# A change to a kernel

A Trainium2 kernel in raw Bass. Each change is traced through the code before it is run; then its result is given, and at the end why.

## The inputs

The reference program's inputs, by name, type and shape:

~~~text
x: float32 [8, 112, 256]
ctx_1024: float32 [8, 375, 256]
condB_tau: float32 [8]
fside_BxS2_0: float32 [8, 375]
condB_pt: float32 [8]
_lenS2: int32 [8]
L0_xcond_Wq: float32 [256, 256]
L0_xcond_bq: float32 [256]
L0_xcond_Wk: float32 [256, 256]
L0_xcond_bk: float32 [256]
L0_xcond_Wv: float32 [256, 256]
L0_xcond_bv: float32 [256]
L0_xcond_Wo: float32 [256, 256]
L0_xcond_bo: float32 [256]
L0_ffn_w1: float32 [1024, 256]
L0_ffn_conv_w: float32 [1024, 1, 3]
L0_ffn_conv_b: float32 [1024]
L0_ffn_w2: float32 [256, 1024]
L1_xcond_W_a: float32 [256, 256]
L1_xcond_W_c: float32 [256, 512]
L1_ffn_W1: float32 [8, 256, 1024]
L1_ffn_b1: float32 [8, 1024]
L1_ffn_W2: float32 [8, 1024, 256]
L1_ffn_b2: float32 [8, 256]
L1_ffn_Wr: float32 [256, 8]
L1_ffn_br: float32 [8]
~~~

## The kernel

This version passes the check below. Parts that the changes do not touch are left out, as marked.

~~~python
import concourse.bass as bass
from concourse import mybir
from contextlib import ExitStack, nullcontext
def pixart_block(nc, A, out):
    fp32 = mybir.dt.float32
    bf16 = mybir.dt.bfloat16
    i32 = mybir.dt.int32
    ALU = mybir.AluOpType
    ACT = mybir.ActivationFunctionType
    X = mybir.AxisListType.X
    B, T, D = A["x"].shape
    L = A["ctx_1024"].shape[1]
    NH, DK = 16, 16
    KT = 3
    LT = L // KT
    DC = D // 128
    HM = NH // DC
    HG = 4
    NG = NH // HG
    F0 = A["L0_ffn_w1"].shape[0]
# ... lines 21 to 27 stand in the diff
    TERMS = [(0, 0), (0, 1), (0, 2), (1, 0), (1, 1), (2, 0)]
    KS = 16 * len(TERMS)
    KD = KS + 3
    KX = KD + 3
    MAGIC = 12582912.0
    EPS = 1e-5
    QMAX = 127.0
    ctx = ExitStack()
    with ctx:
        def sb(name, shape, dt=fp32):
            return ctx.enter_context(nc.sbuf_tensor(name, shape, dt))
        def sem(name):
            return ctx.enter_context(nc.semaphore(name))
        def dram(name, shape, dt=fp32):
            return nc.dram_tensor(name, shape, dt).ap()
        d_k = [dram(f"d_k{i}", [DC, 3, 128, L], bf16) for i in range(2)]
        d_q = [dram(f"d_q{i}", [DC, 3, 128, T], bf16) for i in range(2)]
        d_nm = [dram(f"d_nm{i}", [3 * NH, T], bf16) for i in range(2)]
        d_delta = dram("d_delta", [B, 3, L], bf16)
        d_mask = dram("d_mask", [B, 3 * L])
        d_x3 = dram("d_x3", [B, T, D])
        d_xn3 = dram("d_xn3", [B, T, D])
        d_eb = dram("d_eb", [3, NE, FB], bf16)
        XW = 2 * D + 2
        d_xs = dram("d_xs", [NB * 128, XW])
        EW = DC * F1 + M1 * D
        W = sb("W", [128, NE, EW])
        late = W[:, :, :].rearrange("p e n -> p (e n)")
        LATE0 = 3 * EW
        taken = [LATE0]
        def carve(words):
            a = taken[0]
            taken[0] += words
            assert taken[0] <= (NE - 1) * EW
            return late[:, a:a + words]
        kst = [carve(NH * L // 2).bitcast(bf16).rearrange("p (h l) -> p h l", h=NH) for _ in range(2)]
        qst = [carve(NH * T // 2).bitcast(bf16).rearrange("p (h t) -> p h t", h=NH) for _ in range(2)]
        pexp = [carve(KT * HG * T).rearrange("p (k n) -> p k n", k=KT) for _ in range(2)]
        vaug = [carve(KT * NH * 32).rearrange("p (k h c) -> p k h c", k=KT, h=NH) for _ in range(2)]
        kf = carve(DC * L).rearrange("p (m l) -> p m l", m=DC)
        kr = carve(DC * L).rearrange("p (m l) -> p m l", m=DC)
        kt3 = carve(3 * DC * L // 2).bitcast(bf16).rearrange("p (m t l) -> p m t l", t=3, m=DC)
        st3 = W[:, NE - 1, :]
        nat_qkv = st3[:, 0:3 * 512].rearrange("p (w m d) -> p w m d", w=3, m=DC)
        nat_o = st3[:, 1536:2048].rearrange("p (m d) -> p m d", m=DC)
        nat_c = st3[:, 2048:3072].rearrange("p (m d) -> p m d", m=DC)
        nat_f = [W[:, 2, i * 2048:(i + 1) * 2048] for i in range(2)]
# ... lines 75 to 84 stand in the diff
        w1T = sb("w1T", [128, DC, F0], bf16)
        w2T = sb("w2T", [128, M0, D], bf16)
        bq = sb("bq", [128, DC])
        bk4 = sb("bk4", [128, DC])
        bv = sb("bv", [128, DC])
        bo_b = sb("bo_b", [T, D])
        br_b = sb("br_b", [T, NE])
        cw = sb("cw", [128, M0, 3])
        cb = sb("cb", [128, M0])
        idf = sb("idf", [128, 128])
        idb = sb("idb", [128, 128], bf16)
# ... lines 96 to 101 stand in the diff
        prep8 = spare[:, 0:12 * L].bitcast(fp32).rearrange("p (k l) -> p k l", k=6)
        prepb = spare[:, 12 * L:15 * L].rearrange("p (k l) -> p k l", k=3)
        prepi = sb("prepi", [B, 1], i32)
        prepc = sb("prepc", [B, 5])
        HOLD = 12752
        hold = sb("hold", [128, HOLD])
        used = [0]
        def hb(rows, *dims, dt=fp32):
            n = 1
            for d in dims:
                n *= d
            words = n if dt == fp32 else (n + 1) // 2
            a = used[0]
            used[0] += words
            assert used[0] <= HOLD, used[0]
            v = hold[0:rows, a:a + words]
            if dt != fp32:
                v = v.bitcast(dt)
            if len(dims) == 2:
                v = v.rearrange("p (a b) -> p a b", a=dims[0])
            if len(dims) == 3:
                v = v.rearrange("p (a b c) -> p a b c", a=dims[0], b=dims[1])
            return v
        cx = hb(LT, KT, D)
        xn0 = hb(T, D)
# ... lines 127 to 146 left out
        zero = hb(128, D + 1)
        x3 = zero[0:T, 0:D]
        xm = hb(T, D)
        ebn = hold[0:NE, used[0]:used[0] + FB]
        msk = hb(T, 3, L)
        al = hb(T, L)
        alT = hb(LT, KT, T)
        xn2T = hb(128, DC, T)
        tT = hb(128, DC, T)
        cT = hb(128, DC, T)
        thx = hb(T, D)
        scr = hb(T, L)
        big = W[:, NE - 1, :]
        hs = big[:, 0:M0 * (T + 2)].rearrange("p (m t) -> p m t", m=M0)
        yc = big[:, 1024:1024 + M0 * T].rearrange("p (m t) -> p m t", m=M0)
        th = big[:, 2048:2048 + M0 * T].rearrange("p (m t) -> p m t", m=M0)
        hq = big[:, 3072:3072 + M0 * T // 2].bitcast(bf16).rearrange("p (m t) -> p m t", m=M0)
        stB = big[:, 1920:1920 + T]
        dg = big[0:T, 2944:2944 + T]
        used[0] = 0
        xall = hb(T, B, XW)
        w8 = hb(T, B, NE)
        thr, cmp1 = (hb(128, NE, NB - NE + 1) for _ in range(2))
        jix = hb(128, NB, NE - 1)
        earlier = hb(128, NE, NE)
# ... lines 172 to 179 stand in the diff
        oh, m_d3, m_e3, base = (hb(T, B, NE) for _ in range(4))
        ohb = hb(T, B, NE, dt=bf16)
        cmp2 = hb(128, NB, NE - 1)
        cmp3 = hb(128, NE, NE)
        nblk, bs = (hb(128, NE) for _ in range(2))
        ebj = hb(128, NB + 1)
        ebi = hb(1, NB + 1).bitcast(i32)
        sel = hb(3 * NE, NB)
        rid = hb(128, 4)
        tid = hb(128, 4).bitcast(i32)
        selx = w1T[0:3 * NE, :, :].rearrange("p k f -> p (k f)")[:, 0:NB * 128].rearrange("p (j c) -> p j c", j=NB)
        ebt = w2T[0:3 * NE, :, :].rearrange("p m d -> p (m d)")[:, 0:FB]
        lgall = sb("lgall", [T, B, NE])
        tau = sb("tau", [128, B])
        mx = sb("mx", [T, NH])
        rs = sb("rs", [T, NH])
        nr = sb("nr", [T, NH])
        nm = sb("nm", [T, 3, NH], bf16)
        nmT = sb("nmT", [3 * NH, T], bf16)
        bst = sb("bst", [T, 4, 6])
        mv = sb("mv", [T, 4, 2])
        ve = sb("ve", [T, 4])
        rstd = sb("rstd", [T, 4])
        tiny = sb("tiny", [T, 16])
        brow = kf[0:1].rearrange("o m l -> o (m l)")[:, 0:2 * D].rearrange("o (w d) -> o w d", w=2)
        bperm = kr[0:1].rearrange("o m l -> o (m l)")[:, 0:2 * D].rearrange("o (w d) -> o w d", w=2)
        mi = sb("mi", [T, B], i32)
        m_g = sb("m_g", [T, 8, B])
        tri = sb("tri", [T, T], bf16)[:, :]
        ps = ctx.enter_context(nc.psum_tensor("ps", [128, 8, 512], fp32))
        pS = [ps[:, i, :] for i in range(3)]
        pU = ps[:, 3, :]
        pO = ps[:, 4, :]
        pAB = ps[:, 5:7, :]
        pC = ps[:, 7, :]
        pCb = pC.bitcast(bf16)
        pOb = pO.bitcast(bf16)
        alT_ps = sem("alT_ps")
        alT_sb = sem("alT_sb")
        al_ready = sem("al_ready")
# ... lines 220 to 225 stand in the diff
        bo_made = sem("bo_made")
        wscl_made = sem("wscl_made")
        win_loaded = sem("win_loaded")
        tr_w = sem("tr_w")
        qkvT_sb = sem("qkvT_sb")
        qkv_loaded = sem("qkv_loaded")
        mask_written = sem("mask_written")
        mask_made = sem("mask_made")
        f_loaded = sem("f_loaded")
        eb_step = sem("eb_step")
        delta_written = sem("delta_written")
        delta_made = sem("delta_made")
        co_loaded = sem("co_loaded")
        bk4_made = sem("bk4_made")
        bperm_made = sem("bperm_made")
        c_ps = sem("c_ps")
        c_sb = sem("c_sb")
        cnt_ps = sem("cnt_ps")
        const_loaded = sem("const_loaded")
        cxT_ps = sem("cxT_ps")
        cxT_sb = sem("cxT_sb")
        cx_loaded = sem("cx_loaded")
        cxt_loaded = sem("cxt_loaded")
        dg2_ps = sem("dg2_ps")
        dg2_ready = sem("dg2_ready")
        dve_step = sem("dve_step")
        e_ready = sem("e_ready")
        eb_loaded = sem("eb_loaded")
        eb_made = sem("eb_made")
        eb_written = sem("eb_written")
        ebt_loaded = sem("ebt_loaded")
        exp_done = sem("exp_done")
        f_ps = sem("f_ps")
        g_made = sem("g_made")
# ... lines 260 to 267 stand in the diff
        idents = sem("idents")
        iota_made = sem("iota_made")
        k_evac = sem("k_evac")
        k_ps = sem("k_ps")
        k_written = sem("k_written")
        kh_made = sem("kh_made")
        km_made = sem("km_made")
        kr_made = sem("kr_made")
        kst_loaded = sem("kst_loaded")
        kt3_ready = sem("kt3_ready")
        lg_ready = sem("lg_ready")
        m_d = sem("m_d")
        m_e = sem("m_e")
        m_iota = sem("m_iota")
        m_oh = sem("m_oh")
        m_slots = sem("m_slots")
        msk_loaded = sem("msk_loaded")
        mx_done = sem("mx_done")
        mx_loaded = sem("mx_loaded")
        nmT_ps = sem("nmT_ps")
        nmT_sb = sem("nmT_sb")
        nm_loaded = sem("nm_loaded")
        nm_ready = sem("nm_ready")
        nm_written = sem("nm_written")
        o_evac = sem("o_evac")
# ... lines 293 to 323 left out
        w_loaded = sem("w_loaded")
# ... lines 325 to 344 left out
        xn3_stored = sem("xn3_stored")
# ... lines 346 to 348 left out
        y_ps = sem("y_ps")
# ... lines 350 to 359 left out
        def blocks(eng):
            return eng.value_load(ebi[0:1, NB:NB + 1], min_val=SURE, max_val=NB)
# ... lines 362 to 369 left out
        def _(sp):
            def rows(b):
                if b >= 1:
                    sp.wait_ge(cxT_ps, b)
                sp.dma_start(cx[:, :, :], A["ctx_1024"][b].rearrange("(k p) d -> p k d", p=LT)).then_inc(cx_loaded, 16)
# ... lines 375 to 378 left out
                sp.dma_start(x0[b % 2][:, :], A["x"][b]).then_inc(x_loaded, 16)
# ... lines 380 to 397 left out
            def p_stackq(b):
# ... lines 399 to 402 left out
                for r, (tq, _) in enumerate(TERMS):
# ... lines 404 to 412 left out
            def u_cx(b):
                if b >= 1:
                    sp.wait_ge(c_ps, b)
                sp.dma_start(cx_t[:, :, :], A["ctx_1024"][b].rearrange("(k p) d -> p k d", p=LT)).then_inc(cxt_loaded, 16)
# ... lines 417 to 424 left out
            def store(b):
# ... lines 426 to 428 left out
                sp.dma_start(d_xn3[b], xm[:, :]).then_inc(xn3_stored, 16)
# ... lines 430 to 448 left out
            sp.dma_start(prep8[:, 0, :], A["fside_BxS2_0"]).then_inc(prep_loaded, 16)
            for i, n in ((1, "Wk"), (0, "Wq"), (2, "Wv")):
                sp.dma_start(nat_qkv[:, i], A[f"L0_xcond_{n}"].rearrange("(m p) d -> p m d", p=128)).then_inc(qkv_loaded, 16)
            rows(0)
            sp.dma_start(prepc[:, 0:1], A["condB_pt"].unsqueeze(1)).then_inc(win_loaded, 16)
            sp.dma_start(prepi[:, :], A["_lenS2"].unsqueeze(1)).then_inc(win_loaded, 16)
            sp.dma_start(nat_f[0].rearrange("p (m d) -> p m d", m=M0), A["L0_ffn_w1"].rearrange("(m p) d -> p m d", p=128)).then_inc(f_loaded, 16)
            sp.dma_start(nat_f[1].rearrange("p (m d) -> p m d", m=DC), A["L0_ffn_w2"].rearrange("(m p) d -> p m d", p=128)).then_inc(f_loaded, 16)
            sp.dma_start(nat_o, A["L0_xcond_Wo"].rearrange("(m p) d -> p m d", p=128)).then_inc(co_loaded, 16)
            sp.dma_start(nat_c, A["L1_xcond_W_c"].rearrange("(m p) d -> p m d", p=128)).then_inc(co_loaded, 16)
# ... lines 459 to 474 left out
            sp.dma_start(ebt, d_eb.rearrange("t e f -> (t e) f")).then_inc(ebt_loaded, 16)
            sp.wait_ge(x3_stored, 16 * (B - 1))
            sp.wait_ge(xn3_stored, 16 * (B - 1))
# ... lines 478 to 482 left out
            sp.wait_ge(xn3_stored, 16 * B)
# ... lines 484 to 493 left out
        def _(pe):
            def mm(o, l, r, start, stop):
                return pe.matmul(o, lhsT=l, rhs=r, start=start, stop=stop, skip_group_check=True)
            def tr(o, i, ident):
                n = i.shape[0]
                return pe.transpose(o, i, ident[0:n, 0:n])
            pe.wait_ge(idents, 1)
            pe.wait_ge(qkv_loaded, 16 * 3)
            for w in (1, 0, 2):
                for m in range(DC):
                    for k in range(DC):
                        a = (k * DC + m) * 128
                        last = tr(ps[:, w, a:a + 128], nat_qkv[:, w, m, k * 128:k * 128 + 128], idf)
                last.then_inc(tr_qkv, 1)
            pe.wait_ge(bperm_made, 1)
            for w in range(2):
                for m in range(DC):
                    last = mm(pO[:, 2 * w + m:2 * w + m + 1], bperm[0:1, w, 128 * m:128 * m + 128], onesf[0:1, 0:1],
# ... lines 512 to 514 left out
            def w_sum(b):
                if b == 0:
                    pe.wait_ge(wsum_made, 2)
                    mm(pU[:, 0:2], onesf[:, :], wsum[:, :], True, True).then_inc(prep_ps, 1)
            @batch
            def w_bo(b):
                if b == 0:
                    pe.wait_ge(const_loaded, 16 * 8)
                    pe.wait_ge(w_evac, 7)
                    for k in range(DC):
                        last = mm(pU[0:T, 0:D], bv[:, k:k + 1].to_broadcast([128, T]), WoT[:, k, :], k == 0, k == DC - 1)
                    last.then_inc(prep_ps, 1)
            @batch
            def w_tr(b, n):
                if b == 0:
# ... lines 530 to 541 left out
                    for m in range(DC):
                        if n < 2:
                            for k in range(2):
                                last = tr(bank[:, k * D + m * 128:k * D + m * 128 + 128],
                                          nat_c[:, m, (2 * n + k) * 128:(2 * n + k) * 128 + 128], idf)
                        elif n == 2:
                            for k in range(DC):
                                last = tr(bank[:, k * D + m * 128:k * D + m * 128 + 128], nat_o[:, m, k * 128:k * 128 + 128], idf)
                        elif n < 5:
                            for t in range(m * M0 // 2, (m + 1) * M0 // 2):
                                a = t * D + (n - 3) * 128
                                last = tr(bankb[:, t * 128:t * 128 + 128], qw_b[0][:, a:a + 128], idb)
                        else:
                            for t in range(4):
                                a = m * F0 + (4 * (n - 5) + t) * 128
                                last = tr(bankb[:, t * D + m * 128:t * D + m * 128 + 128], qw_b[1][:, a:a + 128], idb)
                    last.then_inc(tr_w, 1)
            @batch
            def p_cxT(b):
# ... lines 561 to 568 left out
                for k in range(DC):
                    for t in range(KT):
                        last = tr(pAB[:, k, LT * t:LT * t + LT], cx[:, t, 128 * k:128 * k + 128], idf)
                last.then_inc(cxT_ps, 1)
                pe.wait_ge(xn0_ready, b + 1)
                for k in range(DC):
                    last = tr(pAB[:, k, 384:384 + T], xn0[:, 128 * k:128 * k + 128], idf)
                last.then_inc(xn0T_ps, 1)
            @batch
            def p_k(b):
                pe.wait_ge(cxT_sb, b + 1)
                pe.wait_ge(xn0T_sb, b + 1)
                for m in range(DC):
                    for k in range(DC):
                        last = mm(pAB[:, m, 0:L], WkT[:, k, m, :], cxT[b % 3][:, k, :], k == 0, k == DC - 1)
                last.then_inc(k_ps, 1)
            @batch
            def p_vq(b):
                pe.wait_ge(k_evac, b + 1)
                for t in range(KT):
                    for k in range(DC):
                        last = mm(pAB[0:LT, t // 2, (t % 2) * D:(t % 2) * D + D], cxT[b % 3][:, k, LT * t:LT * t + LT],
                                  WvT[:, k, :], k == 0, k == DC - 1)
                last.then_inc(v_ps, 1)
                for m in range(DC):
                    for k in range(DC):
                        last = mm(pAB[:, 1, D + T * m:D + T * m + T], WqT[:, k, m, :], xn0T[:, k, :], k == 0, k == DC - 1)
                last.then_inc(q_ps, 1)
            @batch
            def a_scores(b, h):
# ... lines 599 to 605 left out
                mm(pS[h % 3][0:T, 0:L], qst[b % 2][0:KD, h, :], kst[b % 2][0:KD, h, :], True, True).then_inc(s_ps, 1)
            @batch
            def a_max(b):
# ... lines 609 to 611 left out
                tr(pOb[0:3 * NH, 0:T], nm[:, :, :].rearrange("p t h -> p (t h)"), idb).then_inc(nmT_ps, 1)
            @batch
            def a_scoresT(b, g):
                if g == 0:
                    pe.wait_ge(nm_loaded, 16 * (b + 1))
                for t in range(KT):
# ... lines 618 to 620 left out
                    for j in range(HG):
                        last = mm(pS[n % 3][0:LT, T * j:T * j + T], kst[b % 2][0:KX, HG * g + j, LT * t:LT * t + LT],
# ... lines 623 to 625 left out
            def a_pv(b, g):
# ... lines 627 to 630 left out
                for t in range(KT):
                    for j in range(HG):
                        last = mm(pO[32 * j:32 * j + 32, T * g:T * g + T], vaug[b % 2][0:LT, t, HG * g + j, :],
# ... lines 634 to 636 left out
            def t_oT(b):
# ... lines 638 to 642 left out
                for g in range(NG):
                    last = tr(pC[0:T, 128 * g:128 * g + 128], osb[:, T * g:T * g + T], idf)
                last.then_inc(oT_ps, 1)
            @batch
            def t_onT(b):
                pe.wait_ge(on_ready, b + 1)
                for k in range(DC):
                    last = tr(pC[:, T * k:T * k + T], on[:, 128 * k:128 * k + 128], idf)
                last.then_inc(onT_ps, 1)
            @batch
            def t_oproj(b):
                pe.wait_ge(onT_sb, b + 1)
                for k in range(DC):
                    last = mm(pC[0:T, 0:D], onT[:, k, :], WoT[:, k, :], k == 0, k == DC - 1)
                last.then_inc(oproj_ps, 1)
            @batch
            def t_xqT(b):
                pe.wait_ge(xq_ready, b + 1)
                for k in range(DC):
                    tr(pCb[:, T * k:T * k + T], xq[:, 128 * k:128 * k + 128], idb)
                mm(pC[:, 128:128 + T], onesf[0:T, :], dg[:, :], True, True).then_inc(xqT_ps, 1)
            @batch
            def t_h(b, half):
# ... lines 666 to 668 left out
                for m in range(M0 // 2):
                    for k in range(DC):
                        f = (half * M0 // 2 + m) * 128
                        last = mm(pC[:, T * m:T * m + T], w1T[:, k, f:f + 128], xqT[:, k, :], k == 0, k == DC - 1)
                last.then_inc(h_ps, 1)
            @batch
            def t_amcT(b):
                pe.wait_ge(amc_ready, b + 1)
                tr(pC[0:T, 0:128], amc[:, :], idf).then_inc(amcT_ps, 1)
            @batch
            def t_dg2(b):
                pe.wait_ge(dg2_ready, b + 1)
                mm(pC[:, 128:128 + T], onesf[0:T, :], dg[:, :], True, True).then_inc(dg2_ps, 1)
            @batch
            def t_down(b):
                pe.wait_ge(hq_ready, b + 1)
                for m in range(M0):
                    last = mm(pC[0:T, 0:D], hq[:, m, :], w2T[:, m, :], m == 0, m == M0 - 1)
                last.then_inc(f_ps, 1)
            @batch
            def u_xn2T(b):
# ... lines 690 to 694 left out
                for k in range(DC):
                    last = tr(pU[:, T * k:T * k + T], xm[:, 128 * k:128 * k + 128], idf)
                last.then_inc(xn2T_ps, 1)
            @batch
            def u_t(b):
# ... lines 700 to 702 left out
                for m in range(DC):
                    for k in range(DC):
                        last = mm(pU[:, T * m:T * m + T], Wa[:, k, 128 * m:128 * m + 128], xn2T[:, k, :], k == 0, k == DC - 1)
                last.then_inc(t_ps, 1)
            @batch
            def u_sc(b):
                pe.wait_ge(t_sb, b + 1)
                for k in range(DC):
                    last = mm(pU[0:T, 0:L], tT[:, k, :], cxT[b % 3][:, k, :], k == 0, k == DC - 1)
                last.then_inc(sc_ps, 1)
            @batch
            def u_alT(b):
                pe.wait_ge(al_ready, b + 1)
                for t in range(KT):
                    last = tr(pU[0:LT, T * t:T * t + T], al[:, LT * t:LT * t + LT], idf)
                last.then_inc(alT_ps, 1)
            @batch
            def u_c(b):
                pe.wait_ge(alT_sb, b + 1)
                pe.wait_ge(cxt_loaded, 16 * (b + 1))
                for m in range(DC):
                    for t in range(KT):
                        last = mm(pU[:, T * m:T * m + T], cx_t[:, t, 128 * m:128 * m + 128], alT[:, t, :], t == 0, t == KT - 1)
                last.then_inc(c_ps, 1)
            @batch
            def u_wc(b):
                pe.wait_ge(c_sb, b + 1)
                for k in range(2 * DC):
                    last = mm(pU[0:T, 0:D], cT[:, k, :] if k < DC else xn2T[:, k - DC, :], WcT[:, k, :],
# ... lines 732 to 734 left out
            def u_router(b):
                pe.wait_ge(xn3_ready, b + 1)
                pe.wait_ge(thx_ready, b + 1)
                for k in range(DC):
                    last = tr(pU[:, T * k:T * k + T], xm[:, 128 * k:128 * k + 128], idf)
                last.then_inc(xn3T_ps, 1)
                pe.wait_ge(xn3T_sb, b + 1)
                for k in range(DC):
                    last = mm(pU[0:T, 256:256 + NE], cT[:, k, :], Wr[:, k, :], k == 0, k == DC - 1)
# ... lines 744 to 786 left out
                a_scoresT(i - 1, 1)
                a_pv(i - 1, 0)
                a_scoresT(i - 1, 2)
                t_dg2(i - 2)
                a_pv(i - 1, 1)
                w_tr(i, 2)
                u_router(i - 3)
                w_tr(i, 3)
                w_tr(i, 4)
            pe.wait_ge(filled, 1)
            pe.wait_ge(m_oh, 1)
            pe.wait_ge(x2_ready, B)
            mm(pC[0:T, 0:B * NE], tri[0:T, 0:T], ohb.rearrange("t b e -> t (b e)"), True, False)
            for b in range(B - 1):
                n = B - 1 - b
                mm(pC[0:T, (b + 1) * NE:B * NE], onesb[0:T, 0:T], ohb[:, b:b + 1, :].to_broadcast([T, n, NE]), False, n == 1)
            for b in range(B):
                last = mm(pC[:, B * NE:B * NE + NE], onesb[0:T, :], ohb[:, b, :], b == 0, b == B - 1)
            last.then_inc(cnt_ps, 1)
            pe.wait_ge(m_slots, 1)
            def e_xT(j):
                pe.wait_ge(xs_loaded[j % 4], 16 * (j // 4 + 1))
                if j >= 1:
                    pe.wait_ge(xT_sb, j)
                for k in range(DC):
# ... lines 812 to 844 stand in the diff
                return pe.value_load(ebi[0:1, j:j + 1], min_val=0, max_val=NE - 1)
            e_xT(0)
            pe.wait_ge(sel_ready, 1)
            pe.wait_ge(ebt_loaded, 16)
            pe.wait_ge(w_loaded, 16 * 2 * NE)
            total = blocks(pe)
            e_up(0)
            e_xT(1)
            for j in range(NB):
                if j + 1 < NB:
                    with filled_block(pe, total, j + 1):
                        e_up(j + 1)
# ... lines 857 to 863 stand in the diff
            def copy(dst, src):
                return act.activation(dst, src, ACT.Copy)
            def load_expert(e):
                act.dma_start(W[:, e, 0:DC * F1].rearrange("p (k f) -> p k f", k=DC),
# ... lines 868 to 875 stand in the diff
                act.wait_ge(tr_qkv, n + 1)
                for k in range(DC):
                    last = copy(dst[:, k, :, :].rearrange("p m (d h) -> p m d h", h=HM),
                                ps[:, w, k * D:k * D + D].rearrange("p (m h d) -> p m d h", m=DC, h=HM))
                last.then_inc(qkvT_sb, 1)
            act.wait_ge(tr_qkv, 3)
            copy(WvT[:, :, :].rearrange("p k d -> p (k d)"), ps[:, 2, :]).then_inc(qkvT_sb, 1)
            act.dma_start(tau[:, :], A["condB_tau"].partition_broadcast(128)).then_inc(const_loaded, 16)
            act.dma_start(bv[:, :], A["L0_xcond_bv"].rearrange("(k p) -> p k", p=128),
                          allow_slow_non_contiguous=True).then_inc(const_loaded, 16)
            act.dma_start(bo_b[:, :], A["L0_xcond_bo"].partition_broadcast(T)).then_inc(const_loaded, 16)
            act.dma_start(br_b[:, :], A["L1_ffn_br"].partition_broadcast(T)).then_inc(const_loaded, 16)
            act.dma_start(cw[:, :, :], A["L0_ffn_conv_w"].rearrange("(m p) o j -> p m (o j)", p=128)).then_inc(const_loaded, 16)
            act.dma_start(cb[:, :], A["L0_ffn_conv_b"].rearrange("(m p) -> p m", p=128),
# ... lines 890 to 895 stand in the diff
                    act.wait_ge(mask_made, 1)
                    act.activation(prep8[:, 5, :], prep8[:, 2, :], ACT.Exp, scale=-1.0 / 128.0).then_inc(gauss_made, 1)
            @batch
            def w_sb(b, n):
                if b == 0:
                    act.wait_ge(tr_w, n + 1)
                    bank = (pC, pU)[n % 2]
                    if n < 2:
                        dst = WcT[:, 2 * n:2 * n + 2, :].rearrange("p k d -> p (k d)")
                    elif n == 2:
                        dst = WoT[:, :, :].rearrange("p k d -> p (k d)")
                    elif n < 5:
                        dst = w1T[:, n - 3, :]
                    else:
                        dst = w2T[:, 4 * (n - 5):4 * (n - 5) + 4, :].rearrange("p m d -> p (m d)")
                    copy(dst, bank if n < 3 else bank.bitcast(bf16)).then_inc(w_evac, 1)
            @batch
            def w_early(b):
                if b < 3:
                    if b == 0:
                        act.wait_ge(w_evac, 7)
                        act.wait_ge(eb_written, 16)
                    load_expert(b)
            @batch
            def w_late(b):
# ... lines 921 to 931 left out
            def p_cxT(b):
# ... lines 933 to 936 left out
                copy(cxT[b % 3][:, :, :], pAB[:, :, 0:L]).then_inc(cxT_sb, 1)
                if b >= 1:
                    act.wait_ge(q_ps, b)
                copy(xn0T[:, :, :], pAB[:, :, 384:384 + T]).then_inc(xn0T_sb, 1)
            @batch
            def p_kf(b):
# ... lines 943 to 947 left out
                for m in range(DC):
                    last = act.activation(kf[:, m, :], pAB[:, m, 0:L], ACT.Identity, bias=bk4[:, m:m + 1], scale=0.25)
# ... lines 950 to 959 left out
            def p_v(b):
# ... lines 961 to 966 left out
                for t in range(KT):
                    last = copy(vaug[b % 2][0:LT, t, :, 0:DK],
                                pAB[0:LT, t // 2, (t % 2) * D:(t % 2) * D + D].rearrange("p (h c) -> p h c", c=DK))
# ... lines 970 to 989 left out
            def t_osb(b):
# ... lines 991 to 993 left out
                copy(osb[:, :], pO[:, 0:HG * T]).then_inc(o_evac, 1)
# ... lines 995 to 1010 left out
            def t_center(b, half):
# ... lines 1012 to 1016 left out
                for m in range(half * M0 // 2, (half + 1) * M0 // 2):
                    last = act.activation(yc[:, m, :], hs[:, m, 1:1 + T], ACT.Identity, bias=cb[:, m:m + 1], scale=cw[:, m, 1:2])
                last.then_inc(yc_done, 1)
            @batch
            def t_tanh(b, half):
# ... lines 1022 to 1024 left out
                ms = slice(half * M0 // 2, (half + 1) * M0 // 2)
# ... lines 1026 to 1039 left out
            def u_e(b):
# ... lines 1041 to 1043 left out
                act.activation(al[:, :], scr, ACT.Exp, bias=tiny[:, 8:9], accum_out=tiny[:, 9:10]).then_inc(e_ready, 1)
# ... lines 1045 to 1075 left out
                w_early(i - 2)
                w_late(i - 2)
                p_cxT(i)
                u_e(i - 3)
                p_kf(i)
                p_km(i)
                t_xqT(i - 2)
                u_alT(i - 3)
                w_gauss(i)
                t_center(i - 2, 0)
                t_center(i - 2, 1)
                u_c(i - 3)
                t_tanh(i - 2, 0)
                t_tanh(i - 2, 1)
                u_thx(i - 3)
                a_exp(i - 1, 0)
                a_exp(i - 1, 1)
                p_v(i)
                p_qh(i)
                w_sb(i, 0)
                u_router(i - 3)
                p_qm(i)
                a_exp(i - 1, 2)
                a_exp(i - 1, 3)
                w_sb(i, 1)
                u_xn2T(i - 2)
# ... lines 1102 to 1116 stand in the diff
            pool.memset(idb[:, :], 0.0)
            pool.memset(onesf[:, :], 1.0)
            pool.memset(onesb[:, :], 1.0)
            pool.memset(tri, 1.0)
            pool.memset(expo[:, :], -0.5).then_inc(ones_made, 1)
            pool.iota(prep8[:, 1, :], [[1, L]], base=0, channel_multiplier=0, allow_small_or_imprecise_dtypes=True)\
                .then_inc(iota_made, 1)
            pool.wait_ge(ones_made, 1)
            for m in (idf, idb):
                last = pool.affine_select(out=m[:, :], in_=m[:, :], compare_op=ALU.not_equal, fill=1.0, base=0,
                                          pattern=[[-1, 128]], channel_multiplier=1)
            last.then_inc(idents, 1)
            pool.affine_select(out=tri, in_=tri, compare_op=ALU.is_gt, fill=0.0, base=0,
                               pattern=[[1, T]], channel_multiplier=-1).then_inc(filled, 1)
            @batch
            def w_fill(b, n):
                if b == 0:
                    pool.wait_ge(filled, n)
                    if n == 1:
                        pool.wait_ge(ln_rstd[0], 1)
                        for i in range(2):
                            pool.memset(kst[i][96:128, :, :], 1.0)
                            last = pool.memset(qst[i][96:128, :, :], 1.0)
                    if n == 2:
                        for i in range(2):
                            last = pool.memset(vaug[i][:, :, :, :], 1.0)
                    if n == 3:
                        last = pool.memset(zero, 0.0)
                    last.then_inc(filled, 1)
                    pool.wait_ge(filled, n + 1)
            @batch
# ... lines 1148 to 1154 stand in the diff
                        pool.tensor_tensor(ebn, ebn, eb3[:, 0, :], ALU.subtract).then_inc(eb_step, 1)
                    if n == 2:
                        pool.wait_ge(eb_step, 2)
                        pool.tensor_copy(eb3[:, 1, :], ebn).then_inc(eb_step, 1)
                    if n == 3:
                        pool.wait_ge(eb_step, 3)
                        pool.tensor_tensor(eb3[:, 2, :], ebn, eb3[:, 1, :], ALU.subtract).then_inc(eb_made, 1)
            @batch
            def rstd_of(b, which):
                pool.wait_ge(ln_in[which], b + 1)
                pool.tensor_tensor(rstd[:, which:which + 1], ve[:, which:which + 1], expo[0:T, :], ALU.pow)\
                    .then_inc(ln_rstd[which], 1)
            @batch
            def p_kr(b):
                pool.wait_ge(kh_made, b + 1)
                if b >= 1:
                    pool.wait_ge(km_made, b)
                pool.tensor_tensor(kr, kf, kt3[:, :, 0, :], ALU.subtract).then_inc(kr_made, 1)
            @batch
            def p_kl(b):
                pool.wait_ge(km_made, b + 1)
                pool.tensor_tensor(kt3[:, :, 2, :], kr, kt3[:, :, 1, :], ALU.subtract).then_inc(kt3_ready, 1)
            @batch
            def p_qr(b):
                pool.wait_ge(qh_made, b + 1)
# ... lines 1180 to 1229 left out
            for b in range(B):
                pool.indirect_dma_start(d_xs, bass.IndirectOffsetOnAxis(ap=mi[:, b:b + 1], axis=0), xall[:, b, :], None)\
# ... lines 1232 to 1234 left out
            for j in range(NB):
                with filled_block(pool, total, j):
                    pool.wait_ge(y_sb, j + 1)
                    pool.indirect_dma_start(out.rearrange("b t d -> (b t) d"),
                                            bass.IndirectOffsetOnAxis(ap=tid[:, j % 4:j % 4 + 1], axis=0),
# ... lines 1240 to 1243 left out
        def _(dve):
# ... lines 1245 to 1263 left out
            dve.tensor_copy(bq[:, :], pO[:, 0:2])
            ts(bk4[:, :], pO[:, 2:4], 0.25, None, ALU.mult, ALU.bypass).then_inc(bk4_made, 1)
# ... lines 1266 to 1321 left out
            def p_q(b):
# ... lines 1323 to 1327 left out
                for m in range(DC):
                    last = ts(qf[:, m, :], pAB[:, 1, D + T * m:D + T * m + T], bq[:, m:m + 1], tau[:, b:b + 1],
# ... lines 1330 to 1374 left out
            def t_xq(b):
# ... lines 1376 to 1386 left out
                ts(dg[:, :], idf[0:T, 0:T], tiny[:, 1:2], None, ALU.mult, ALU.bypass).then_inc(xq_ready, 1)
# ... lines 1388 to 1410 left out
            def t_silu(b, half):
                dve.wait_ge(th_ready, 2 * b + half + 1)
                ms = slice(half * M0 // 2, (half + 1) * M0 // 2)
# ... lines 1414 to 1422 left out
            def t_q2(b):
# ... lines 1424 to 1426 left out
                ts(dg[:, :], idf[0:T, 0:T], tiny[:, 10:11], None, ALU.mult, ALU.bypass).then_inc(dg2_ready, 1)
# ... lines 1428 to 1446 left out
            def u_ln(b):
                if b >= 1:
                    dve.wait_ge(xn3T_ps, b)
                    dve.wait_ge(xn3_stored, 16 * b)
# ... lines 1451 to 1536 left out
            step(dve.tensor_reduce(m_g[:, 0, :], lgall[:, :, :], X, ALU.max))
            step(tt(oh, lgall[:, :, :], bc(m_g[:, 0, :]), ALU.is_equal))
            step(tt(oh, oh, w8, ALU.mult))
            step(dve.tensor_reduce(m_g[:, 1, :], oh, X, ALU.max))
            step(tt(oh, oh, bc(m_g[:, 1, :]), ALU.is_equal))
            dve.tensor_copy(ohb, oh).then_inc(m_oh, 1)
            tt(m_d3, lgall[:, :, :], bc(m_g[:, 0, :]), ALU.subtract).then_inc(m_d, 1)
            dve.wait_ge(cnt_ps, 1)
            step(tt(cmp1, pC[:, B * NE:B * NE + NE].unsqueeze(2).to_broadcast([128, NE, NB - NE + 1]), thr, ALU.is_gt))
            step(dve.tensor_reduce(nblk, cmp1, X, ALU.add))
            step(tt(cmp3, earlier, nblk.unsqueeze(1).to_broadcast([128, NE, NE]), ALU.mult))
            step(dve.tensor_reduce(bs, cmp3, X, ALU.add))
            step(dve.scalar_tensor_tensor(base, bs[0:T, :].unsqueeze(1).to_broadcast([T, B, NE]), 128.0,
                                          pC[0:T, 0:B * NE].rearrange("p (b e) -> p b e", e=NE), ALU.mult, ALU.add))
            step(tt(base, base, oh, ALU.mult))
            step(dve.tensor_reduce(m_g[:, 4, :], base, X, ALU.add))
            step(dve.tensor_copy(mi[:, :], m_g[:, 4, :]))
            dve.wait_ge(m_e, 1)
            step(dve.tensor_reduce(m_g[:, 2, :], m_e3, X, ALU.add))
            dve.reciprocal(xall[:, :, XW - 2], m_g[:, 2, :]).then_inc(m_slots, 1)
            step(tt(cmp2, jix, bs[:, 1:NE].unsqueeze(1).to_broadcast([128, NB, NE - 1]), ALU.is_ge))
            tt(ebj[:, NB:NB + 1], bs[:, NE - 1:NE], nblk[:, NE - 1:NE], ALU.add)
            step(dve.tensor_reduce(ebj[:, 0:NB], cmp2, X, ALU.add))
            dve.tensor_copy(ebi[:, :], ebj[0:1, :])
            step(ts(sel, ebj[0:3 * NE, 0:NB], erow, None, ALU.is_equal, ALU.bypass))
            dve.tensor_copy(selx, sel.unsqueeze(2).to_broadcast([3 * NE, NB, 128])).then_inc(sel_ready, 1)
# ... lines 1563 to 1581 stand in the diff
                    dve.wait_ge(y_stored, 16 * (j - 1))
# ... lines 1583 to 1602 stand in the diff
    import concourse.bacc as _bacc
    from concourse import mybir as _mybir
    from concourse.bass_utils import run_bass_kernel_spmd as _run
    nc = _bacc.Bacc("TRN2", target_bir_lowering=False, num_devices=1)
    arrays, aps = {}, {}
    for name in _INS:
# ... lines 1609 to 1614 stand in the diff
    return r.results[0]["out_x"]
~~~

## The check

Each version is built for the chip and then run in the instruction-level simulator with its race detector on. The run must end, and the outputs must be finite and agree with the reference within bounds. A version can fail by a data race, a semaphore race, a deadlock, NaN or inf, wrong values, a read of memory that it has not written, or a refusal by the build. The simulator fills memory that was never written with NaN and refuses most reads of bytes that still belong to an earlier tile.

## Change 1, to the kernel above

~~~diff
--- before.py
+++ after.py
@@ -21,7 +21,7 @@
     M0 = F0 // 128
     NE, _, F1 = A["L1_ffn_W1"].shape
     M1 = F1 // 128
-    FB = F1 + D
+    FB = D
     NT = B * T
     NB = NT // 128 + NE - 1
     SURE = -(-NT // 128)
@@ -75,10 +75,9 @@
         qw_a = [W[:, 1, i * 2048:(i + 1) * 2048] for i in range(2)]
         qw_b = [W[:, 0, i * 1024:(i + 1) * 1024].bitcast(bf16) for i in range(2)]
         eb3 = W[0:NE, 0, 2048:2048 + 3 * FB // 2].bitcast(bf16).rearrange("e (t f) -> e t f", t=3)
-        WqT = sb("WqT", [128, DC, DC, 128])
-        WkT = sb("WkT", [128, DC, DC, 128])
-        WvT = sb("WvT", [128, DC, D])
-        WoT = sb("WoT", [128, DC, D])
+        proj = sb("proj", [128, DC * F1])
+        WqT, WkT = (proj[:, i * 512:(i + 1) * 512].rearrange("p (k m d) -> p k m d", k=DC, m=DC) for i in range(2))
+        WvT, WoT = (proj[:, i * 512:(i + 1) * 512].rearrange("p (k d) -> p k d", k=DC) for i in (2, 3))
         WcT = sb("WcT", [128, 2 * DC, D])
         Wa = sb("Wa", [128, DC, D])
         Wr = sb("Wr", [128, DC, NE])
@@ -96,6 +95,7 @@
         onesf = sb("onesf", [128, 128])
         onesb = sb("onesb", [128, 128], bf16)
         expo = sb("expo", [128, 1])
+        b1T = sb("b1T", [128, NE * M1])
         wsum = sb("wsum", [128, 2])
         wscl = sb("wscl", [128, 2, 2])
         spare = kst[1][0:B].rearrange("p h l -> p (h l)")
@@ -172,8 +172,8 @@
         ecol = hb(3 * NE, 1)
         erow = hb(3 * NE, 1)
         assert used[0] <= FREE
-        hx = hb(128, 2, F1)
         hxT = hb(128, 2, M1, 128)
+        w1st = [hb(128, DC * F1), proj[:, :]]
         xsb = hb(128, 4, XW)
         xsT = hb(128, 2, DC, 128)
         ysb = hb(128, 2, D)
@@ -220,6 +220,8 @@
         amcT_ps = sem("amcT_ps")
         amc_ready = sem("amc_ready")
         bias_loaded = sem("bias_loaded")
+        b1_loaded = sem("b1_loaded")
+        w1_staged = sem("w1_staged")
         qr_made = sem("qr_made")
         qm_made = sem("qm_made")
         qh_made = sem("qh_made")
@@ -260,8 +262,6 @@
         gauss_made = sem("gauss_made")
         gelu_done = sem("gelu_done")
         h1_ps = sem("h1_ps")
-        hT_ps = sem("hT_ps")
-        hT_sb = sem("hT_sb")
         h_evac = sem("h_evac")
         h_ps = sem("h_ps")
         hq_ready = sem("hq_ready")
@@ -812,33 +812,22 @@
                     last = tr(pC[:, 128 * k:128 * k + 128], xsb[:, j % 4, 128 * k:128 * k + 128], idf)
                 last.then_inc(xT_ps, 1)
             def e_up(j):
-                e = expert(j)
                 pe.wait_ge(xT_sb, j + 1)
+                pe.wait_ge(w1_staged, j + 1)
                 if j >= 2:
-                    pe.wait_ge(gelu_done, 2 * (j - 1))
-                for n in range(F1 // 512):
-                    o = ps[:, 2 * (j % 2) + n, :]
-                    mm(o, selx[:, j, :], ebt[:, 512 * n:512 * n + 512], True, False)
+                    pe.wait_ge(gelu_done, M1 * (j - 1))
+                for f in range(M1):
+                    o = ps[:, 2 * (j % 2) + f // 4, 128 * (f % 4):128 * (f % 4) + 128]
                     for k in range(DC):
-                        last = mm(o, xsT[:, j % 2, k, :], late[:, bass.ds(e * EW + k * F1 + 512 * n, 512)], False, k == DC - 1)
+                        last = mm(o, w1st[j % 2][:, k * F1 + 128 * f:k * F1 + 128 * f + 128], xsT[:, j % 2, k, :], k == 0, k == DC - 1)
                     last.then_inc(h1_ps, 1)
-            def e_hT(j):
-                for n in range(2):
-                    pe.wait_ge(gelu_done, 2 * j + n + 1)
-                    if j >= 1:
-                        pe.wait_ge(hT_sb, 2 * (j - 1) + n + 1)
-                    for f in range(M1 // 2):
-                        g = n * M1 // 2 + f
-                        last = tr(pAB[:, n, 128 * f:128 * f + 128], hx[:, j % 2, 128 * g:128 * g + 128], idf)
-                    last.then_inc(hT_ps, 1)
             def e_down(j):
                 e = expert(j)
                 if j >= 1:
                     pe.wait_ge(y_sb, j)
-                mm(pO[:, 0:D], selx[:, j, :], ebt[:, F1:FB], True, False)
+                mm(pO[:, 0:D], selx[:, j, :], ebt, True, False)
                 for f in range(M1):
-                    if f % 4 == 0:
-                        pe.wait_ge(hT_sb, 2 * j + f // 4 + 1)
+                    pe.wait_ge(gelu_done, M1 * j + f + 1)
                     last = mm(pO[:, 0:D], hxT[:, j % 2, f, :], late[:, bass.ds(e * EW + DC * F1 + f * D, D)], False, f == M1 - 1)
                 last.then_inc(y_ps, 1)
             def expert(j):
@@ -857,7 +846,6 @@
                         if j + 2 < NB:
                             e_xT(j + 2)
                 with filled_block(pe, total, j):
-                    e_hT(j)
                     e_down(j)
         @block.scalar
         def _(act):
@@ -868,8 +856,7 @@
                               A["L1_ffn_W1"][e].rearrange("(k p) f -> p k f", p=128)).then_inc(w_loaded, 16)
                 act.dma_start(W[:, e, DC * F1:EW].rearrange("p (m d) -> p m d", m=M1),
                               A["L1_ffn_W2"][e].rearrange("(m p) d -> p m d", p=128)).then_inc(w_loaded, 16)
-            for i, (n, cols) in enumerate((("L1_ffn_b1", slice(0, F1)), ("L1_ffn_b2", slice(F1, FB)))):
-                act.dma_start(ebn[:, cols], A[n]).then_inc(eb_loaded, 16)
+            act.dma_start(ebn, A["L1_ffn_b2"]).then_inc(eb_loaded, 16)
             act.dma_start(brow[0:1, 0], A["L0_xcond_bq"].unsqueeze(0)).then_inc(bias_loaded, 16)
             act.dma_start(brow[0:1, 1], A["L0_xcond_bk"].unsqueeze(0)).then_inc(bias_loaded, 16)
             for n, (w, dst) in enumerate(((1, WkT), (0, WqT))):
@@ -890,6 +877,7 @@
                           allow_slow_non_contiguous=True).then_inc(const_loaded, 16)
             act.dma_start(Wa[:, :, :], A["L1_xcond_W_a"].rearrange("(m p) d -> p m d", p=128)).then_inc(const_loaded, 16)
             act.dma_start(Wr[:, :, :], A["L1_ffn_Wr"].rearrange("(m p) d -> p m d", p=128)).then_inc(const_loaded, 16)
+            act.dma_start(b1T[:, :], A["L1_ffn_b1T"]).then_inc(b1_loaded, 16)
             @batch
             def w_gauss(b):
                 if b == 0:
@@ -1102,15 +1090,18 @@
             act.wait_ge(m_d, 1)
             act.activation(m_e3, m_d3, ACT.Exp).then_inc(m_e, 1)
             act.wait_ge(sel_ready, 1)
+            act.wait_ge(b1_loaded, 16)
             total = blocks(act)
             for j in range(NB):
                 with filled_block(act, total, j):
-                    for n in range(2):
-                        act.wait_ge(h1_ps, 2 * j + n + 1)
-                        if j >= 2:
-                            act.wait_ge(hT_ps, 2 * (j - 2) + n + 1)
-                        act.activation(hx[:, j % 2, 512 * n:512 * n + 512], ps[:, 2 * (j % 2) + n, :], ACT.Gelu)\
-                           .then_inc(gelu_done, 1)
+                    e = act.value_load(ebi[0:1, j:j + 1], min_val=0, max_val=NE - 1)
+                    if j >= 2:
+                        act.wait_ge(y_ps, j - 1)
+                    for f in range(M1):
+                        if f % 4 == 0:
+                            act.wait_ge(h1_ps, M1 * j + f + 4)
+                        act.activation(hxT[:, j % 2, f, :], ps[:, 2 * (j % 2) + f // 4, 128 * (f % 4):128 * (f % 4) + 128],
+                                       ACT.Gelu, bias=b1T[:, bass.ds(e * M1 + f, 1)]).then_inc(gelu_done, 1)
         @block.gpsimd
         def _(pool):
             pool.memset(idf[:, :], 0.0)
@@ -1148,7 +1139,7 @@
             def w_eb(b, n):
                 if b == 0:
                     if n == 0:
-                        pool.wait_ge(eb_loaded, 32)
+                        pool.wait_ge(eb_loaded, 16)
                         pool.tensor_copy(eb3[:, 0, :], ebn).then_inc(eb_step, 1)
                     if n == 1:
                         pool.wait_ge(eb_step, 1)
@@ -1563,19 +1554,17 @@
             def e_xT(j):
                 dve.wait_ge(xT_ps, j + 1)
                 if j >= 2:
-                    dve.wait_ge(h1_ps, 2 * (j - 1))
+                    dve.wait_ge(h1_ps, M1 * (j - 1))
                 dve.tensor_copy(xsT[:, j % 2], pC[:, 0:D].rearrange("p (k t) -> p k t", k=DC)).then_inc(xT_sb, 1)
+            def e_stage(j):
+                e = dve.value_load(ebi[0:1, j:j + 1], min_val=0, max_val=NE - 1)
+                if j >= 2:
+                    dve.wait_ge(h1_ps, M1 * (j - 1))
+                dve.tensor_copy(w1st[j % 2], late[:, bass.ds(e * EW, DC * F1)]).then_inc(w1_staged, 1)
             def e_tokens(j):
                 dve.wait_ge(xs_loaded[j % 4], 16 * (j // 4 + 1))
                 step(ts(rid[:, j % 4:j % 4 + 1], xsb[:, j % 4, XW - 1:XW], -1.0, float(NT), ALU.mult, ALU.add))
                 dve.tensor_copy(tid[:, j % 4:j % 4 + 1], rid[:, j % 4:j % 4 + 1])
-            def e_hT(j):
-                for n in range(2):
-                    dve.wait_ge(hT_ps, 2 * j + n + 1)
-                    if j >= 2:
-                        dve.wait_ge(y_ps, j - 1)
-                    dve.tensor_copy(hxT[:, j % 2, 4 * n:4 * n + 4, :].rearrange("p f t -> p (f t)"), pAB[:, n, :])\
-                       .then_inc(hT_sb, 1)
             def e_y(j):
                 dve.wait_ge(y_ps, j + 1)
                 if j >= 2:
@@ -1583,20 +1572,24 @@
                 dve.scalar_tensor_tensor(ysb[:, j % 2, :], pO[:, 0:D], xsb[:, j % 4, XW - 2:XW - 1], xsb[:, j % 4, D:2 * D],
                                          ALU.mult, ALU.add).then_inc(y_sb, 1)
             dve.wait_ge(sel_ready, 1)
+            dve.wait_ge(w_loaded, 16 * 2 * NE)
+            dve.wait_ge(xn3_stored, 16 * B)
+            e_stage(0)
+            e_stage(1)
             e_xT(0)
             e_xT(1)
             total = blocks(dve)
             for j in range(NB):
                 if j + 2 < NB:
                     with filled_block(dve, total, j + 1):
+                        e_stage(j + 2)
                         e_xT(j + 2)
                 with filled_block(dve, total, j):
                     e_tokens(j)
-                    e_hT(j)
                     e_y(j)
 _INS = ['x', 'ctx_1024', 'condB_tau', 'fside_BxS2_0', 'condB_pt', '_lenS2', 'L0_xcond_Wq', 'L0_xcond_bq', 'L0_xcond_Wk',
         'L0_xcond_bk', 'L0_xcond_Wv', 'L0_xcond_bv', 'L0_xcond_Wo', 'L0_xcond_bo', 'L0_ffn_w1', 'L0_ffn_conv_w',
-        'L0_ffn_conv_b', 'L0_ffn_w2', 'L1_xcond_W_a', 'L1_xcond_W_c', 'L1_ffn_W1', 'L1_ffn_b1', 'L1_ffn_W2', 'L1_ffn_b2',
+        'L0_ffn_conv_b', 'L0_ffn_w2', 'L1_xcond_W_a', 'L1_xcond_W_c', 'L1_ffn_W1', 'L1_ffn_W2', 'L1_ffn_b2',
         'L1_ffn_Wr', 'L1_ffn_br']
 def kernel(**inputs):
     import numpy as _np
@@ -1609,6 +1602,9 @@
         a = _np.ascontiguousarray(inputs[name])
         arrays[f"in_{name}"] = a
         aps[name] = nc.dram_tensor(f"in_{name}", a.shape, _mybir.dt.from_np(a.dtype), kind="ExternalInput").ap()
+    b1T = _np.ascontiguousarray(_np.asarray(inputs["L1_ffn_b1"]).reshape(8, 8, 128).transpose(2, 0, 1).reshape(128, 64))
+    arrays["in_L1_ffn_b1T"] = b1T
+    aps["L1_ffn_b1T"] = nc.dram_tensor("in_L1_ffn_b1T", b1T.shape, _mybir.dt.float32, kind="ExternalInput").ap()
     out = nc.dram_tensor("out_x", inputs["x"].shape, _mybir.dt.float32, kind="ExternalOutput").ap()
     pixart_block(nc, aps, out)
     r = _run(nc, [arrays], core_ids=[0])
~~~

### Trace

1. Hunks in order.
   - `FB` goes from F1 + D to D, so `d_eb`, `eb3`, `ebn` and `ebt` narrow.
   - `WqT`, `WkT`, `WvT`, `WoT` become slices of one tensor `proj`.
   - `b1T` [128, NE*M1] is new.
   - `hx` leaves `hold`; `hxT` moves up and `w1st` is (a hold carve, `proj`).
   - `b1_loaded` and `w1_staged` arrive; `hT_ps` and `hT_sb` go.
   - PE: `e_up` produces the transposed hidden directly, `e_hT` is removed, and `e_down` waits on `gelu_done`.
   - ACT: one bias load instead of two, a `b1T` load, and Gelu with a register-offset bias into `hxT`.
   - Pool: `eb_loaded` 32 becomes 16.
   - DVE: `e_stage` copies W1 of a block's expert to `w1st`; `e_hT` goes.
   - Host: `b1T` is built, and `L1_ffn_b1` leaves `_INS`.

2. Sizes. `nat_qkv` of 3*512 words gives DC = 2 and D = 256. The host reshape (8, 8, 128) gives NE = 8, M1 = 8, F1 = 1024. `proj` has 2*1024 = 2048 words; its four slices are 0:512, 512:1024, 1024:1536 and 1536:2048, which fill it exactly and match the old four tensors in bytes. In `hold`, `hx` took 2*1024 = 2048 words and `w1st[0]` takes 2048, so `xsb` and all later carves keep their offsets. The only SBUF growth is `b1T`, 64 words or 256 bytes per partition. The growth is small.

3. Narrowed bias table. `eb3` takes 3*256/2 = 384 words, bitcast to 768 bf16, split t = 3 by 256. `ebt` is `[:, 0:FB]`, 256 columns on 24 rows, and `d_eb` is [3, 8, 256], rearranged to 24 by 256. Can Pool read `ebn` half filled? There is one DMA into it now, `act.dma_start(ebn, A["L1_ffn_b2"]).then_inc(eb_loaded, 16)`, and the wait is 16. The full increment is what the Trainium skill's DMA page asks for. `mm(pO[:, 0:D], selx[:, j, :], ebt, True, False)` reads 256 columns into 256. Consistent.

4. Does the math of `e_up` hold? For f, k: lhsT is `w1st[...][:, k*1024+128f : +128]`, that is W1 rows k*128+p and columns 128f..128f+127. rhs is `xsT[:, j%2, k, :]`, 128 features by 128 tokens. The output is [hidden in chunk f, token]. `hxT[:, j%2, f, :]` receives that layout, which `e_down` uses as lhsT against W2 chunk f at `DC*F1 + f*D`. The product is [token, D]. The layout is right.

5. Bias. `b1T[p, e*8+f]` comes from transpose(2, 0, 1) of b1[e, f, p], so it is b1[e, 128f+p]. The Gelu's partition p is hidden unit 128f+p. Each partition gets its own bias, before the function, as the ScalarE page states (func(scale*in+bias), with a [128,1] pointer operand). `b1_loaded` of 16 precedes the loop, and `ebi` is behind `sel_ready`. The offset e*8+f ranges over 0..63, inside 64 columns. Whether a register offset in a bias operand is accepted is not something the Trainium skill says; it is an ordinary fp32 SBUF access pattern, and the kernel already uses register offsets for the matmul moving operand.

6. PSUM groups. Four groups of 128 columns share one bank, each with start at k = 0. Does a later start destroy an earlier group? The PSUM page says the first-matmul flag clears bits over the bank and leaves data. Group f ends at k = 1 before group f+1 starts, so no open sum loses its bits. Columns 0:512 of banks 2*(j%2) and 2*(j%2)+1 are used.

7. Bank conflict between Gelu and PE. For j = 0: ACT waits `h1_ps` 4, when bank 0 is complete (the increment is inside `for f`), then reads bank 0 while PE writes bank 1. At f = 4 it waits 8. For j = 1: the waits are 12 and 16, banks 2 and 3. PE's `e_up(2)` returns to banks 0, 1 after `gelu_done` >= 8, all of block 0. `e_up(10)` waits 72, all of blocks 0..8. No two engines meet in a bank. Banks 5 and 6 simply fall idle in this phase.

8. `hxT` reuse. ACT block j writes slot j%2 after `y_ps` >= j-1. For j = 2 that is 1, so `e_down(0)` has finished. PE reads chunk f after `gelu_done` >= 8j+f+1; for j = 0, f = 0 that is 1. ACT is strict FIFO, so the count names the chunk. The removed hT waits guarded `hx` and the pAB copies, which no longer exist.

9. `w1st` reuse and the possible cycle. DVE runs stage 0, stage 1, xT 0, xT 1. PE `e_up(0)` needs `xT_sb` 1 and `w1_staged` 1. DVE's stage 2 waits `h1_ps` 8, which `e_up(0)` supplies; then xT 2 waits `xT_ps` 3. PE supplies it after `e_up(1)` (`w1_staged` 2, `xT_sb` 2) through `e_xT(2)`. Then `e_y(0)` waits `y_ps` 1: `e_down(0)` needs `gelu_done` 8, and ACT block 0 needs only `h1_ps`. Trip j = 1: stage 3 waits 16, met by `e_up(1)`; PE's `e_up(2)` needs `w1_staged` 3, already given. At the last trip no stage is issued, since `j + 2 < NB` is false. Stage J overwrites a slot whose reader is `e_up(J-2)`, complete at 8*(J-1). Ordered, with no cycle.

10. Conditional blocks. Stage j+2 stands under filled block j+1 and `e_up(j+2)` under j+2, so production covers consumption. An unfilled block's `ebi` is a count of `cmp2` over seven entries, so it stays 0..7. `late[:, e*4096 : +2048]` stays inside 8*4096.

11. Who used `proj` before stage 1 overwrites it? ACT's evacuations wrote it and PE's `p_k`, `p_vq`, `w_bo`, `t_oproj` read it. All those matmuls precede the `cnt_ps` increment in PE order, and matmuls complete in program order per the TensorE page. DVE has `dve.wait_ge(cnt_ps, 1)` well before `e_stage`. That closes this write.

12. Who used the bytes of `w1st[0]`? The old `hxT` lay there but was first written later, so the early write needs its own proof. The region lies over second-phase buffers after FREE, whose exact offset is left out. PE's reads end before `cnt_ps`. ACT's uses precede `m_e`, which DVE awaited. The DMA reading `xm` is `sp.dma_start(d_xn3[b], xm...)`, and `dve.wait_ge(xn3_stored, 16 * B)` covers it. The DMA from `x3` reads the start of `zero`. The hidden lines leave this part unproved but nothing printed breaks it.

13. Source data for the stage: `dve.wait_ge(w_loaded, 16 * 2 * NE)` is the full total of 256 from sixteen DMAs, so all weights have landed. `ebi` was copied before `selx`, whose increment `sel_ready` DVE awaits. A strided register-offset SBUF copy on DVE is legal.

14. Forecast. The riskiest new access is the early DVE write of `w1st[0]` over dead `hold` buffers, closed by `cnt_ps`, `m_e` and `dve.wait_ge(xn3_stored, 16 * B)`. Next is the overwrite of `proj`, closed by `cnt_ps`. A small remainder lies with the hidden offsets and the register-held bias operand. No printed line leads to a failure, so a pass is expected.

Verdict before the run: it passes the check (chance of passing: 80 in 100).

### Result

The version passed the check. It also gave the right result on a Trainium2 chip.

## Why change 1 passed

A near version failed with a data race:

~~~text
PsumBankConflict: PSUM bank conflict (core 0): Activation READ(ps) and the earlier PE WRITE(ps) both use PSUM bank 0, partitions 0-31, and nothing orders them: the earlier instruction is PE instruction #1665 and engine Activation is only synchronized with PE instructions through #1659.
Prior Instruction I-2633 :  PE Matmult out=[dt.float32@ps_set+384:[[4096, 128], [1, 128]]] in=[dt.float32@hold_set+10732:[[12752, 128], [1, 128]], dt.float32@hold_set+7908:[[12752, 128], [1, 128]]] start_tensor_calc=False stop_tensor_calc=True tile_size=(128, 128) tile_position=(0, 0)  update:S[h1_ps]++1
[cut]
~~~

From that version to this one:

~~~diff
--- before.py
+++ after.py
@@ -1099,5 +1099,6 @@
                         act.wait_ge(y_ps, j - 1)
                     for f in range(M1):
-                        act.wait_ge(h1_ps, M1 * j + f + 1)
+                        if f % 4 == 0:
+                            act.wait_ge(h1_ps, M1 * j + f + 4)
                         act.activation(hxT[:, j % 2, f, :], ps[:, 2 * (j % 2) + f // 4, 128 * (f % 4):128 * (f % 4) + 128],
                                        ACT.Gelu, bias=b1T[:, bass.ds(e * M1 + f, 1)]).then_inc(gelu_done, 1)
~~~

The easiest place to break is ACT reading a PSUM bank while PE is still filling it. `e_up` now puts four 128-column chunks into each bank, and `last.then_inc(h1_ps, 1)` sits inside `for f`, so the semaphore rises once per chunk rather than once per bank. The passing code waits only at `if f % 4 == 0`, for `M1 * j + f + 4`. For block 0 that is 4, then 8: the whole bank is written before its first Gelu.

The near version waited `M1 * j + f + 1`. The message names PE's write at `ps_set+384`, the k = 1 matmul of chunk 3 in bank 0, instruction #1665, with Activation synchronized only through #1659. Three chunks of two matmuls separate them, so #1659 is the end of chunk 0. ACT's read is therefore likely the Gelu of chunk 0, at other columns of the same bank.

The deciding rule is on the PSUM page and in the message: guard by bank and quadrant, not by address. In the other direction, `pe.wait_ge(gelu_done, M1 * (j - 1))` keeps `e_up(j)` off a bank pair until block j-2 is evacuated. The page measures such overlaps as a `PSUM_COLLISION` with wrong reads; no chip run of the near version is shown.

The trace in hindsight. The forecast was right. Step 7 decided it: waits 4 and 8 for block 0, 12 and 16 for block 1, and `gelu_done` 72 before `e_up(10)` all recount. The words "after FREE" in step 12 have no printed support: `assert used[0] <= FREE` only puts the start of the `hxT` carve at or before FREE.

Step 12 rested on left-out lines, the value of FREE and the hidden users of the bytes under `w1st[0]` and `hxT`; step 5 left the register-offset bias operand open. The build, the passing check and the right chip result settle that the operand is accepted. The check's race detector reported no pair over those reused bytes in its run, and the right chip result agrees, but neither shows which hidden line orders them.

To carry over. When a PSUM bank is split into chunks that each raise the semaphore, check that the reader waits for the last chunk in the bank, and that the next writer waits until the whole bank has been read.
